# A change to a kernel

A Trainium2 kernel in raw Bass. Each change is traced through the code before it is run; then its result is given, and at the end why.

## The inputs

From the reference program:

~~~python
kernel_name = 'mk_hybrid_d1_jaxref_r4_6315c4'
~~~

The reference program's inputs, by name, type and shape:

~~~text
L0_attn_a_x: float32 [8, 1024, 256]
L0_attn_a_w_attn: float32 [256, 768]
L0_attn_a_b_attn: float32 [768]
L0_attn_a_w_proj: float32 [256, 256]
L0_attn_a_b_proj: float32 [256]
L0_attn_b_x_r: float32 [256]
L0_attn_b_x_w: float32 [256]
L0_attn_b_x_k: float32 [256]
L0_attn_b_x_v: float32 [256]
L0_attn_b_x_a: float32 [256]
L0_attn_b_x_g: float32 [256]
L0_attn_b_k_k: float32 [256]
L0_attn_b_k_a: float32 [256]
L0_attn_b_r_k: float32 [16, 16]
L0_attn_b_W_r: float32 [256, 256]
L0_attn_b_W_k: float32 [256, 256]
L0_attn_b_W_v: float32 [256, 256]
L0_attn_b_W_o: float32 [256, 256]
L0_attn_b_w_lora_a: float32 [256, 64]
L0_attn_b_w_lora_b: float32 [64, 256]
L0_attn_b_w_lora_bias: float32 [256]
L0_attn_b_a_lora_a: float32 [256, 64]
L0_attn_b_a_lora_b: float32 [64, 256]
L0_attn_b_a_lora_bias: float32 [256]
L0_attn_b_g_lora_a: float32 [256, 128]
L0_attn_b_g_lora_b: float32 [128, 256]
L0_attn_b_g_lora_bias: float32 [256]
L0_attn_b_gn_weight: float32 [256]
L0_attn_b_gn_bias: float32 [256]
L0_ffn_gate_weight: float32 [8, 256]
L0_ffn_ln_gamma: float32 [256]
L0_ffn_ln_beta: float32 [256]
L0_ffn_wi: float32 [8, 256, 1024]
L0_ffn_wo: float32 [8, 1024, 256]
L0_ffn_conf_w1: float32 [128, 256]
L0_ffn_conf_b1: float32 [128]
L0_ffn_conf_w2: float32 [1, 128]
L0_ffn_conf_b2: float32 [1]
L0_ffn_comp_w: float32 [1, 256]
L0_ffn_comp_b: float32 [1]
~~~

## The kernel

This version passes the check below. Parts that the changes do not touch are left out, as marked.

~~~python
from contextlib import ExitStack, contextmanager
import numpy as np
import concourse.bass as bass
from concourse import mybir
F32 = mybir.dt.float32
BF16 = mybir.dt.bfloat16
I32 = mybir.dt.int32
U32 = mybir.dt.uint32
ALU = mybir.AluOpType
ACT = mybir.ActivationFunctionType
AX = mybir.AxisListType
P = 128
BATCH, T, C = 8, 1024, 256
TILES = T // P
NT = BATCH * TILES
KC = C // P
HEADS, D = 16, 16
GROUP = 4
PAD = 32
BANK = 512
# ... lines 21 to 23 left out
class Tally:
    def __init__(self, eng, sem, base=0):
        self.eng, self.sem, self.base, self.n = eng, sem, base, 0
    def up(self, ins):
        self.n += 1
        return ins.then_inc(self.sem, 1)
    def done(self):
        self.eng.wait_ge(self.sem, 1 + self.base + self.n)
    def link(self, ins):
        self.up(ins)
        self.done()
def spread(row, parts=P):
    return bass.AP(tensor=row.tensor, offset=row.offset, ap=[[0, parts], *row.ap])
@contextmanager
def semaphores(nc, prefix):
    made = []
    def sem(name, start=1):
        made.append(nc.alloc_semaphore(name=prefix + name))
        if start:
            nc.gpsimd.sem_inc(made[-1], start)
        return made[-1]
# ... lines 45 to 47 left out
GROUPS = HEADS // GROUP
HALF_TILES = TILES // 2
HALF_HEADS = HEADS // 2
QK_ORDER = (0, 2, 1, 3)
def in_banks(g, tiles):
    for heads in range(0, GROUP, max(GROUP // tiles, 1)):
        yield GROUP * g + heads, max(GROUP // tiles, 1)
def maxima(b, g):
    jobs = []
    for qt in reversed(range(TILES)):
        for chunk, tiles in enumerate([GROUP] * ((qt + 1) // GROUP) + [(qt + 1) % GROUP]):
# ... lines 59 to 61 left out
def weights(b, g, kt):
    jobs = []
    for half in range(2):
        tiles = min(HALF_TILES, (half + 1) * HALF_TILES - kt)
        if tiles > 0:
            jobs += [("weights", (b, h, n, kt, half, tiles)) for h, n in in_banks(g, tiles)]
    return jobs
def values_of(b, g, kt):
    return [("values", (b, g, kt, half)) for half in range(2) if kt < (half + 1) * HALF_TILES]
def halves(stage, *what):
    return [(stage, (*what, half)) for half in range(2)]
def turns(stage, b):
    return [job for c in range(KC) for job in halves(stage, b, c)]
def quarters(stage, b):
    return [(stage, (b, n)) for n in range(4)]
OF_GROUP = len(maxima(0, 0))
OF_BATCH = GROUPS * OF_GROUP
# ... lines 79 to 89 stand in the diff
        extra.setdefault(at, []).extend(jobs)
    def spread_out(at, step, jobs):
        for n, job in enumerate(jobs):
            put(at + n * step, job)
    for b in range(BATCH):
# ... lines 95 to 119 stand in the diff
        for g in range(GROUPS):
            for kt in range(TILES):
                jobs = weights(b, g, kt)
                due = values_of(b, g, kt - 1) if kt else []
                for n, job in enumerate(jobs):
                    plan.append(job)
                    if at < len(beside):
                        plan.append(beside[at])
# ... lines 128 to 133 stand in the diff
        plan += extra[at]
    return plan
SLOT_USER = {"turn_x": "act", "project_qk": "act", "project_v": "dve", "maxima": "dve", "turn_max": "act",
             "weights": "act", "turn_out": "dve", "turn_o": "act", "project_o": "dve"}
ATTENTION_RINGS = {"act": (0, 1, 2), "dve": (3, 4, 5)}
class Plan:
    def __init__(self, jobs, users, rings):
        slots = 1 + max(s for ring in rings.values() for s in ring)
        self.uses, self.place, self.jobs = [0] * slots, {}, []
        taken = {ring: 0 for ring in rings.values()}
        for stage, what in jobs:
# ... lines 145 to 153 left out
class Slots:
    def __init__(self, plan, before, filled, emptied):
        self.plan, self.before, self.filled, self.emptied = plan, before, filled, emptied
    def wait_empty(self, eng, s, use):
        eng.wait_ge(self.emptied[s], 1 + self.before[s] + use)
    def wait_filled(self, eng, s, use):
        eng.wait_ge(self.filled[s], 1 + self.before[s] + use + 1)
    def wait_read(self, eng, *uses, alone=False):
        latest = {}
        for job in uses:
            s, use = self.plan.place[job]
            latest[s] = max(latest.get(s, 0), use + 1)
        for s, use in latest.items():
            eng.wait_ge(self.emptied[s], 1 + self.before[s] + use)
            if alone:
                eng.nop(nofuse=True)
def attention(nc, x_in, w_attn, b_attn, w_proj, b_proj, parts_dram, x_out, slots_drams):
    plan = Plan(attention_plan(), SLOT_USER, ATTENTION_RINGS)
    with ExitStack() as ctx:
        def sb(name, shape, dt=F32):
            return ctx.enter_context(nc.sbuf_tensor("at_" + name, shape, dt))
        sem = ctx.enter_context(semaphores(nc, "at_"))
        slot = [ctx.enter_context(nc.psum_tensor(f"at_slot{s}", [P, BANK], F32)) for s in range(SLOTS)]
        values = ctx.enter_context(nc.psum_tensor("at_values", [P, T], F32))
        w_qkv = sb("w_qkv", [P, KC, 3 * C])
        w_o = sb("w_o", [P, KC, C])
        bias_qk = sb("bias_qk", [P, 2 * KC])
        bias_v = sb("bias_v", [P, C])
        bias_o = sb("bias_o", [P, C])
# ... lines 183 to 186 left out
        x_kept = sb("x_kept", [P, TILES, C])
        o_rows = sb("o_rows", [P, TILES, C])
        stats = sb("stats", [P, TILES, 6])
        mean_var = sb("mean_var", [P, TILES, 2])
        std = sb("std", [P, TILES])
        rstd = sb("rstd", [P, TILES])
        turned = sb("turned", [P, KC, T])
        turned_o = sb("turned_o", [P, KC, T])
        qk = sb("qk", [P, 2, T])
        rest = sb("rest", [P, 2, T])
        parts = sb("parts", [P, 2, 3, T], BF16)
        q_stack = sb("q_stack", [P, HEADS, T], BF16)
        k_stack = sb("k_stack", [P, HEADS, T], BF16)
        v_rows = sb("v_rows", [P, TILES, HEADS, PAD])
# ... lines 201 to 203 left out
        max_rows = sb("max_rows", [3 * GROUP, T], BF16)
        NPROB = 2 * GROUP
        prob = sb("prob", [P, NPROB, T])
        out_t = sb("out_t", [P, T])
# ... lines 208 to 213 stand in the diff
        x_kept_in = sem("x_kept_in")
        start_chain = sem("start_chain")
        heads_chain = sem("heads_chain")
        max_chain = sem("max_chain")
        var_ready = sem("var_ready")
        std_ready = sem("std_ready")
        xn_ready = sem("xn_ready")
        with_bias = sem("with_bias")
        filled = [sem(f"filled{s}") for s in range(SLOTS)]
        emptied = [sem(f"emptied{s}") for s in range(SLOTS)]
        qk_ready = sem("qk_ready")
        rest_ready = sem("rest_ready")
# ... lines 226 to 271 stand in the diff
                    if (stage, what) == of_diagonal[-1]:
                        slots.wait_read(pool, *of_diagonal, alone=True)
                        first = ((h // GROUP) * TILES + kt) * GROUP % NPROB
                        block_of = prob[:, first:first + GROUP, kt * P:(kt + 1) * P]
# ... lines 276 to 285 stand in the diff
                return ap[b * TILES + first:b * TILES + first + n].rearrange("n p c -> p n c")
            def load_x(b):
# ... lines 288 to 358 stand in the diff
                elif stage == "project_qk":
                    b, n, half = what
                    if n == 0:
                        slots.wait_read(pe, *[("turn_x", (b, c, half)) for c in range(KC)])
                    oc = QK_ORDER[n]
# ... lines 364 to 367 left out
                elif stage == "project_v":
                    b, quarter = what
                    for n in range(2):
                        t = 2 * quarter + n
                        for k in range(KC):
                            last = pe.matmul(ps[:, n * C:(n + 1) * C], turned[:, k, t * P:(t + 1) * P],
# ... lines 374 to 381 stand in the diff
                    if diagonal:
                        pe.matmul(by_head[:, :, (tiles - 1) * P:tiles * P], ident_bf[:],
                                  mask_q[:].unsqueeze(1).broadcast_to([P, n, P]), start=True, stop=True)
                    for j in range(n):
# ... lines 386 to 388 left out
                elif stage == "turn_max":
                    b, g = what
                    pe.wait_ge(max_ready, 1 + b * GROUPS + g + 1)
                    of_parts = ps[:].bitcast(BF16)
                    for t in range(TILES):
                        last = pe.transpose(of_parts[0:3 * GROUP, t * P:(t + 1) * P],
                                            max_part[:, t, :, :].rearrange("p k g -> p (k g)"), ident_bf[:])
# ... lines 396 to 402 stand in the diff
                    for j in range(n):
                        last = pe.matmul(by_head[:, j, :], k_stack[0:6 * D + 3, h + j, kt * P:(kt + 1) * P],
                                         q_stack[0:6 * D + 3, h + j, q0:q1], start=True, stop=True)
                elif stage == "values":
                    b, g, kt, half = what
                    if half == kt // HALF_TILES:
# ... lines 409 to 416 stand in the diff
                        n = (g * TILES + kt) * GROUP + j
                        last = pe.matmul(values[PAD * j:PAD * j + PAD, lo:q1],
                                         v_rows[:, kt, GROUP * g + j, :], prob[:, n % NPROB, lo:q1],
                                         start=(kt == 0), stop=(q1 == (kt + 1) * P),
# ... lines 421 to 429 stand in the diff
                elif stage == "turn_o":
                    b, c, half = what
                    if c == 0:
                        slots.wait_read(pe, *[("turn_out", (b, g, half)) for g in range(GROUPS)])
# ... lines 434 to 436 left out
                elif stage == "project_o":
                    b, quarter = what
                    if quarter in (0, 2):
                        slots.wait_read(pe, *[("turn_o", (b, c, quarter // 2)) for c in range(KC)])
                    for n in range(2):
                        t = 2 * quarter + n
                        for k in range(KC):
                            last = pe.matmul(ps[:, n * C:(n + 1) * C], turned_o[:, k, t * P:(t + 1) * P],
                                             w_o[:, k, :], start=(k == 0), stop=(k == KC - 1))
                if s is not None:
# ... lines 447 to 454 stand in the diff
                if stage == "root":
# ... lines 456 to 467 stand in the diff
                slots.wait_filled(act, s, use)
                if stage in ("turn_x", "turn_o"):
                    b, c, half = what
                    dst = turned if stage == "turn_x" else turned_o
                    act.activation(dst[:, c, half * BANK:(half + 1) * BANK], ps[:], ACT.Copy)\
                       .then_inc(emptied[s], 1)
                elif stage == "project_qk":
# ... lines 475 to 496 stand in the diff
                    if (stage, what) == weights(b, h // GROUP, kt)[0]:
                        act.wait_ge(prob_used, 1 + max(b * GROUPS * TILES + at - 1, 0))
                    first = (at * GROUP + h % GROUP) % NPROB
                    q1 = (half + 1) * BANK
                    act.activation(prob[:, first:first + n, q1 - tiles * P:q1],
                                   ps[:, 0:n * tiles * P].rearrange("p (n k) -> p n k", n=n), ACT.Exp)\
# ... lines 503 to 518 stand in the diff
                        in_start.up(dve.bn_aggr(mean_var[:, t, :], stats[:, t, :]))
                    in_start.done()
# ... lines 521 to 548 stand in the diff
                    in_max.link(dve.tensor_copy(max_part[:, :, 0, :], neg_max[:, 0, :, heads]))
                    in_max.link(dve.tensor_tensor(max_rest[:], neg_max[:, 0, :, heads], max_part[:, :, 0, :],
                                                  ALU.subtract))
                    in_max.link(dve.tensor_copy(max_part[:, :, 1, :], max_rest[:]))
                    dve.tensor_tensor(max_part[:, :, 2, :], max_rest[:], max_part[:, :, 1, :],
                                      ALU.subtract).then_inc(max_ready, 1)
                if SLOT_USER.get(stage) != "dve":
                    continue
                ps = slot[s]
# ... lines 558 to 563 stand in the diff
                                      ps[:].rearrange("p (n h d) -> p n h d", n=2, d=D),
                                      bias_v[:].rearrange("p (h d) -> p h d", d=D).unsqueeze(1)
                                      .broadcast_to([P, 2, HEADS, D]), ALU.add).then_inc(emptied[s], 1)
                elif stage == "maxima":
                    b, h, n, qt, chunk, tiles = what
# ... lines 569 to 571 left out
                elif stage == "turn_out":
# ... lines 573 to 576 left out
                    dve.tensor_tensor(
                        o_rows[:, tiles_of, GROUP * D * g:GROUP * D * (g + 1)]
                        .rearrange("p t (h d) -> p t h d", d=D),
                        by_tile[:, :, :, 0:D],
                        inv_sum[:, tiles_of, :].unsqueeze(3).broadcast_to([P, HALF_TILES, GROUP, D]),
# ... lines 582 to 588 stand in the diff
EXPERTS, HIDDEN, CAPACITY = 8, 1024, 512
KEPT = EXPERTS * CAPACITY
HC = HIDDEN // P
ST = CAPACITY // P
ROW = C + 2
WEIGHT_COL, TOKEN_COL = C, C + 1
NOBODY = NT * P
def mixture(nc, n, x_in, gate_w, gamma, beta, w_in, w_out, slots_dram, x_out):
    with ExitStack() as outer:
        def sb(name, shape, dt=F32, ctx=outer):
            return ctx.enter_context(nc.sbuf_tensor(f"f{n}_{name}", shape, dt))
        def psum(ctx, name, shape, dt=F32):
            return ctx.enter_context(nc.psum_tensor(f"f{n}_{name}", shape, dt))
        sem = outer.enter_context(semaphores(nc, f"f{n}_"))
# ... lines 603 to 608 left out
        consts = sem("consts")
# ... lines 610 to 616 left out
        with ExitStack() as ctx:
            XBUFS = 3
# ... lines 619 to 621 left out
            base = [sb(f"base{j}", [P, TILES, C], ctx=ctx) for j in range(2)]
# ... lines 623 to 627 left out
            stats = sb("stats", [P, TILES, 6], ctx=ctx)
            mean_var = sb("mean_var", [P, TILES, 2], ctx=ctx)
            roots = sb("roots", [P, 2, TILES], ctx=ctx)
            std = sb("std", [P, 2, TILES], ctx=ctx)
# ... lines 632 to 642 left out
            before = sb("before", [P, P], BF16, ctx=ctx)
            ones = sb("ones", [P, P], BF16, ctx=ctx)
            order = sb("order", [P, EXPERTS], ctx=ctx)
# ... lines 646 to 648 left out
            first = sb("first", [P, TILES], ctx=ctx)
# ... lines 650 to 658 left out
            x_loaded = [sem(f"x_loaded{j}") for j in range(XBUFS)]
# ... lines 660 to 663 left out
            std_ready = sem("std_ready")
# ... lines 665 to 685 left out
            def _(sp):
                def load_x(b):
                    sp.dma_start(x[b % XBUFS][:], x_in[b * TILES:(b + 1) * TILES].rearrange("n p c -> p n c"))\
                      .then_inc(x_loaded[b % XBUFS], 16)
# ... lines 690 to 711 left out
            def _(pool):
# ... lines 713 to 719 left out
                own.up(pool.affine_select(out=ident[:], in_=ident[:], compare_op=ALU.not_equal, fill=1.0, base=0,
                                          pattern=[[-1, P]], channel_multiplier=1))
                own.up(pool.affine_select(out=before[:], in_=before[:], compare_op=ALU.is_gt, fill=0.0, base=0,
                                          pattern=[[1, P]], channel_multiplier=-1))
# ... lines 724 to 745 left out
            def _(pe):
# ... lines 747 to 755 left out
                pe.wait_ge(consts, 1 + 8)
# ... lines 757 to 782 left out
            def _(act):
# ... lines 784 to 788 left out
                for b in range(BATCH):
# ... lines 790 to 792 left out
                    act.activation(std[:], roots[:], ACT.Sqrt).then_inc(std_ready, 1)
# ... lines 794 to 803 left out
                    for k in range(KC):
                        act.wait_ge(turn_ready, 1 + b * KC + k + 1)
                        act.activation(turned[:, k, :], ps_turn[k][:], ACT.Copy).then_inc(turned_ready, 1)
                weigh(BATCH - 1)
            @block.vector
            def _(dve):
                own = Tally(dve, chain)
                wide = [P, TILES, EXPERTS]
                def normalise(b):
                    j = b % 2
                    src = x[b % XBUFS]
                    dve.wait_ge(x_loaded[b % XBUFS], 1 + 16 * (b // XBUFS + 1))
# ... lines 816 to 823 left out
                    dve.tensor_scalar(roots[:, 1, :], mean_var[:, :, 1], 1.0 + LN_EPS, LN_EPS * LN_EPS,
                                      ALU.mult, ALU.add).then_inc(var_ready, 1)
# ... lines 826 to 829 left out
                    dve.wait_ge(std_ready, 1 + b + 1)
# ... lines 831 to 841 left out
                def choose(b):
# ... lines 843 to 846 left out
                    dve.tensor_tensor(logits[:], ps_gate[j][:],
                                      gate_bias[:].unsqueeze(1).broadcast_to(wide), ALU.add).then_inc(logits_ready, 1)
# ... lines 849 to 851 left out
                    dve.tensor_tensor(work[:], logits[:], tops_wide, ALU.subtract).then_inc(shifted, 1)
# ... lines 853 to 865 left out
                def weight_of(b):
# ... lines 867 to 870 left out
                    dve.reciprocal(tok[b % TBUFS][:, :, WEIGHT_COL], total[:]).then_inc(weighed, 1)
                def route(b):
# ... lines 873 to 881 left out
                    dve.scalar_tensor_tensor(out=send_to[b % TBUFS][:], in0=over[:], scalar=float(KEPT), in1=place[:],
                                             op0=ALU.add, op1=ALU.add).then_inc(routed, 1)
# ... lines 884 to 1047 left out
PAIRS = SPAN // 2
# ... lines 1049 to 1051 left out
def recurrence(nc, packed, o_out):
    with ExitStack() as ctx:
        def sb(name, shape, dt=F32):
            return ctx.enter_context(nc.sbuf_tensor("sc_" + name, shape, dt))
        def psum(name, shape):
            return ctx.enter_context(nc.psum_tensor("sc_" + name, shape, F32))
        sem = ctx.enter_context(semaphores(nc, "sc_"))
# ... lines 1059 to 1080 left out
        OPS = 6
# ... lines 1082 to 1091 left out
        consts = sem("consts")
# ... lines 1093 to 1343 left out
PREPARE_SLOTS = 4
# ... lines 1345 to 1349 left out
    halves = lambda stage: [(stage, 0), (stage, 1)]
# ... lines 1351 to 1355 left out
def prepare(nc, x_in, mixes, k_k, k_a, r_k, weights, w_a, w_b, w_bias, a_a, a_b, a_bias, g_a, g_b, g_bias,
# ... lines 1357 to 1359 left out
    with ExitStack() as ctx:
        def sb(name, shape, dt=F32):
            return ctx.enter_context(nc.sbuf_tensor("pr_" + name, shape, dt))
        sem = ctx.enter_context(semaphores(nc, "pr_"))
# ... lines 1364 to 1374 left out
        stats = sb("stats", [P, TILES, 6])
        mean_var = sb("mean_var", [P, TILES, 2])
        std = sb("std", [P, TILES])
        rstd = sb("rstd", [P, TILES])
# ... lines 1379 to 1398 left out
        consts = sem("consts")
        x_loaded = sem("x_loaded")
        var_ready = sem("var_ready")
        std_ready = sem("std_ready")
        xn_ready = sem("xn_ready")
# ... lines 1404 to 1448 left out
            def load_x(f):
                sp.wait_ge(xn_ready, 1 + f * TILES)
                sp.nop(nofuse=True)
                sp.dma_start(x[:], x_in[bass.ds(f * TILES, TILES)].rearrange("n p c -> p n c"))\
                  .then_inc(x_loaded, 16)
# ... lines 1454 to 1707 left out
        sem = ctx.enter_context(semaphores(nc, "fi_"))
# ... lines 1709 to 1722 left out
        consts = sem("consts")
# ... lines 1724 to 1729 left out
        std_ready = sem("std_ready")
        normed = sem("normed")
        with_bias = sem("with_bias")
# ... lines 1733 to 1738 left out
        stored = [sem(f"stored{k}") for k in range(2)]
# ... lines 1740 to 1753 left out
            def load_x(i, k):
                sp.dma_start(x[k][:], x_in[bass.ds((i * 2 + k) * TILES, TILES)].rearrange("n p c -> p n c"))\
                  .then_inc(x_ready[k], 16)
# ... lines 1757 to 1876 left out
    slots = [dram(f"slots{n}", (KEPT, ROW)) for n in range(2)]
# ... lines 1878 to 1911 left out
~~~

## The check

Each version is built for the chip and then run in the instruction-level simulator with its race detector on. The run must end, and the outputs must be finite and agree with the reference within bounds. A version can fail by a data race, a semaphore race, a deadlock, NaN or inf, wrong values, a read of memory that it has not written, or a refusal by the build. The simulator fills memory that was never written with NaN and refuses most reads of bytes that still belong to an earlier tile.

## Change 1, to the kernel above

~~~diff
--- before.py
+++ after.py
@@ -79,11 +79,15 @@
 LEAD = 18
 def attention_plan():
     ahead = [job for b in range(BATCH) for g in range(GROUPS) for job in maxima(b, g)]
-    plan = [("stats", 0), ("root", 0), ("normalise", 0), *turns("turn_x", 0)]
+    plan = [*[("stats", (0, n)) for n in range(4)], ("moments", 0), ("root", 0),
+            *[("normalise", (0, n)) for n in range(4)], *turns("turn_x", 0)]
     for n in range(4):
-        plan += [*halves("project_qk", 0, n), ("split", (0, n)), ("third_part", (0, n))]
-    plan += (ahead[:OF_GROUP] + [("max_parts", (0, 0)), ("turn_max", (0, 0))] + quarters("project_v", 0)
-             + ahead[OF_GROUP:OF_GROUP + LEAD])
+        plan += [*halves("project_qk", 0, n), *halves("split", 0, n), *halves("third_part", 0, n),
+                 ("store_parts", (0, n))]
+        if n % 2:
+            plan += [("load_stack", (0, n - 1)), ("load_stack", (0, n))]
+    plan += [("load_x", 1), *ahead[:OF_GROUP], ("max_parts", (0, 0)), ("turn_max", (0, 0)), *quarters("project_v", 0),
+             ("clear", 0), ("load_kept", 0), *ahead[OF_GROUP:OF_GROUP + LEAD]]
     beside = ahead[OF_GROUP + LEAD:]
     extra = {}
     def put(at, *jobs):
@@ -95,25 +99,35 @@
         first, end = b * OF_BATCH, (b + 1) * OF_BATCH
         for g in range(GROUPS):
             done = first + (g + 1) * OF_GROUP
-            put(done + 3, *values_of(b, g, TILES - 1), ("copy_out", (b, g)))
-            spread_out(done + 8, 3, halves("turn_out", b, g))
+            put(done + 3, *values_of(b, g, TILES - 1), ("copy_out", (b, g, 1)))
+            put(done + 8, ("turn_out", (b, g, 1)))
             if b or g:
                 made = first + g * OF_GROUP - 1 - LEAD
                 put(made, ("max_parts", (b, g)))
                 put(made + 5, ("turn_max", (b, g)))
-        put(first + 70, ("keep", b))
+        spread_out(first + 60, 2, [("keep", (b, t)) for t in range(TILES)])
         spread_out(end + 14, 2, turns("turn_o", b))
         spread_out(end + 24, 3, quarters("project_o", b))
+        put(end + 32, ("store_out", (b, 0)))
+        put(end + 38, ("store_out", (b, 1)))
         if b + 1 < BATCH:
-            put(first + 9, ("stats", b + 1))
-            put(first + 15, ("root", b + 1))
-            put(first + 18, ("normalise", b + 1))
+            put(end + 48, ("load_kept", b + 1))
+            spread_out(first + 9, 1, [("stats", (b + 1, n)) for n in range(4)])
+            put(first + 14, ("moments", b + 1))
+            put(first + 17, ("root", b + 1))
+            spread_out(first + 20, 2, [("normalise", (b + 1, n)) for n in range(4)])
             spread_out(first + OF_GROUP, 2, turns("turn_x", b + 1))
+            if b + 2 < BATCH:
+                put(first + OF_GROUP + 10, ("load_x", b + 2))
             for n in range(4):
                 at = first + (1 + n // 2) * OF_GROUP + 11 + 13 * (n % 2)
                 spread_out(at, 3, halves("project_qk", b + 1, n))
-                put(at + 6, ("split", (b + 1, n)))
-                put(at + 10, ("third_part", (b + 1, n)))
+                spread_out(at + 5, 2, halves("split", b + 1, n))
+                spread_out(at + 9, 2, halves("third_part", b + 1, n))
+                put(at + 12, ("store_parts", (b + 1, n)))
+            for q, at in enumerate((first + 2 * OF_GROUP + 3, first + 2 * OF_GROUP + 4,
+                                    first + 3 * OF_GROUP + 4, end + 1)):
+                put(at, ("load_stack", (b + 1, q)))
             spread_out(end + 4, 1, quarters("project_v", b + 1))
     at = 0
     for b in range(BATCH):
@@ -128,6 +142,10 @@
                     plan += extra.pop(at, [])
                     if due and n >= len(jobs) // 2:
                         plan.append(due.pop(0))
+                        if kt == HALF_TILES and not due:
+                            plan.append(("copy_out", (b, g, 0)))
+                    if kt == HALF_TILES + 1 and n == 0:
+                        plan.append(("turn_out", (b, g, 0)))
                     at += 1
                 plan += due
     for at in sorted(extra):
@@ -208,6 +226,8 @@
         inv_sum = sb("inv_sum", [P, TILES, GROUP])
         no_row = sb("no_row", [P, ROW])
         consts = sem("consts")
+        padded = sem("padded")
+        w_qkv_in = sem("w_qkv_in")
         w_in = sem("w_in")
         bias_ready = sem("bias_ready")
         x_loaded = sem("x_loaded")
@@ -226,46 +246,51 @@
         part2_ready = sem("part2_ready")
         part3_ready = sem("part3_ready")
         parts_out = [sem(f"parts_out{k}") for k in range(2)]
-        stacked = [sem(f"stacked{k}") for k in range(2)]
+        stacked = [sem(f"stacked{q}") for q in range(4)]
         max_ready = sem("max_ready")
         max_stacked = sem("max_stacked")
         causal = sem("causal")
         prob_used = sem("prob_used")
-        out_t_ready = sem("out_t_ready")
+        half_used = sem("half_used")
+        out_t_ready = [sem(f"out_t_ready{half}") for half in range(2)]
         stored = sem("stored")
         no_row_made = sem("no_row_made")
         slots_cleared = sem("slots_cleared")
         ctx.enter_context(nc.allow_non_contiguous_dma(reason="bias columns"))
         nc.all_engine_barrier()
         block = ctx.enter_context(nc.Block())
-        STACK_DMAS = 2 * 6
+        STACK_DMAS = 6
         slots = Slots(plan, [0] * SLOTS, filled, emptied)
         @block.gpsimd
         def _(pool):
             own = Tally(pool, consts)
-            pool.memset(no_row[:, 0:TOKEN_COL], 0.0).then_inc(no_row_made, 1)
-            pool.iota(no_row[:, TOKEN_COL:ROW].bitcast(I32), pattern=[[0, 1]], base=NOBODY, channel_multiplier=0)\
-                .then_inc(no_row_made, 1)
             own.up(pool.memset(ident[:], 0.0))
             own.up(pool.memset(mask_q[:], 0.0))
-            own.up(pool.memset(v_rows[:], 0.0))
-            own.up(pool.memset(k_stack[:], 1.0))
             own.done()
             own.up(pool.affine_select(out=ident[:], in_=ident[:], compare_op=ALU.not_equal, fill=1.0, base=0,
                                       pattern=[[-1, P]], channel_multiplier=1))
             own.up(pool.affine_select(out=mask_q[:], in_=mask_q[:], compare_op=ALU.is_ge, fill=MASKED, base=0,
                                       pattern=[[-1, P]], channel_multiplier=1))
-            own.up(pool.memset(v_rows[:, :, :, D], 1.0))
             own.done()
             own.up(pool.tensor_copy(ident_bf[:], ident[:]))
-            assert own.n == 8
-            pool.wait_ge(w_in, 1 + 16 * 5)
+            assert own.n == 5
+            own = Tally(pool, padded)
+            own.up(pool.memset(k_stack[:], 1.0))
+            own.up(pool.memset(v_rows[:], 0.0))
+            own.done()
+            own.up(pool.memset(v_rows[:, :, :, D], 1.0))
+            assert own.n == 3
+            pool.memset(no_row[:, 0:TOKEN_COL], 0.0).then_inc(no_row_made, 1)
+            pool.iota(no_row[:, TOKEN_COL:ROW].bitcast(I32), pattern=[[0, 1]], base=NOBODY, channel_multiplier=0)\
+                .then_inc(no_row_made, 1)
+            pool.wait_ge(w_in, 1 + 16 * 3)
             for stage, what, s, use in plan.jobs:
                 if stage == "split":
-                    b, n = what
-                    pool.wait_ge(rest_ready, 1 + b * 4 + n + 1)
+                    b, n, half = what
+                    t = slice(half * BANK, (half + 1) * BANK)
+                    pool.wait_ge(rest_ready, 1 + (b * 4 + n) * 2 + half + 1)
                     pool.nop(nofuse=True)
-                    pool.tensor_copy(parts[:, n % 2, 1, :], rest[:, n % 2, :]).then_inc(part2_ready, 1)
+                    pool.tensor_copy(parts[:, n % 2, 1, t], rest[:, n % 2, t]).then_inc(part2_ready, 1)
                 elif stage == "weights":
                     b, h, n, kt, half, tiles = what
                     of_diagonal = [job for job in weights(b, h // GROUP, kt) if job[1][4] == kt // HALF_TILES]
@@ -276,10 +301,11 @@
                         pool.affine_select(out=block_of, in_=block_of, compare_op=ALU.is_ge, fill=0.0, base=0,
                                            pattern=[[0, GROUP], [1, P]], channel_multiplier=-1).then_inc(causal, 1)
                 elif stage == "keep":
-                    pool.wait_ge(x_kept_in, 1 + (what + 1) * 16)
-                    pool.tensor_tensor(x_kept[:], x_kept[:],
-                                       bias_o[:].unsqueeze(1).broadcast_to([P, TILES, C]), ALU.add)\
-                        .then_inc(with_bias, 1)
+                    b, t = what
+                    if t == 0:
+                        pool.wait_ge(x_kept_in, 1 + (b + 1) * 16)
+                        pool.nop(nofuse=True)
+                    pool.tensor_tensor(x_kept[:, t, :], x_kept[:, t, :], bias_o[:], ALU.add).then_inc(with_bias, 1)
         @block.sync
         def _(sp):
             def rows(ap, b, first=0, n=TILES):
@@ -288,71 +314,90 @@
                 if b:
                     slots.wait_read(sp, *turns("turn_x", b - 1), alone=True)
                 sp.dma_start(x[:], rows(x_in, b)).then_inc(x_loaded, 16)
-            def load_stack(b, half):
+            def store_parts(b, n):
+                sp.wait_ge(part3_ready, 1 + (b * 4 + n + 1) * 2)
+                sp.nop(nofuse=True)
+                for q in (n // 2 * 2, n // 2 * 2 + 1):
+                    sp.wait_ge(stacked[q], 1 + b * 16 * STACK_DMAS)
+                    sp.nop(nofuse=True)
+                for k in range(3):
+                    sp.dma_start(parts_dram[QK_ORDER[n], k].rearrange("(d h) t -> h d t", d=D),
+                                 parts[:, n % 2, k, :]).then_inc(parts_out[n % 2], 16)
+            def load_stack(b, q):
                 for k in range(2):
-                    sp.wait_ge(parts_out[k], 1 + 16 * (b * 2 + half + 1))
+                    sp.wait_ge(parts_out[k], 1 + 48 * (b * 2 + q // 2 + 1))
                     sp.nop(nofuse=True)
                 if b:
-                    slots.wait_read(sp, weights(b - 1, 2 * half + 1, TILES - 1)[0], alone=True)
-                for stack, oc, order in ((q_stack, half, (0, 0, 0, 1, 1, 2)), (k_stack, KC + half, (0, 1, 2, 0, 1, 0))):
-                    for blk, k in enumerate(order):
-                        sp.dma_start(stack[blk * D:(blk + 1) * D, half * HALF_HEADS:(half + 1) * HALF_HEADS, :],
-                                     parts_dram[oc, k].rearrange("(h d) t -> d h t", d=D)).then_inc(stacked[half], 16)
-            def store_parts(b, n):
-                sp.wait_ge(part3_ready, 1 + b * 4 + n + 1)
+                    slots.wait_read(sp, weights(b - 1, q, TILES - 1)[-1], alone=True)
+                heads = slice(q * GROUP, (q + 1) * GROUP)
+                of_half = slice(q % 2 * GROUP, (q % 2 + 1) * GROUP)
+                for stack, oc, same in ((q_stack, q // 2, True), (k_stack, KC + q // 2, False)):
+                    by_head = parts_dram[oc].rearrange("k (d h) t -> k d h t", d=D)[:, :, of_half, :]\
+                        .rearrange("k d h t -> k d (h t)")
+                    for blk, part, n in ((0, 0, 3), (3, 1, 2), (5, 2, 1)):
+                        if same:
+                            src = by_head[part]
+                            src = bass.AP(tensor=src.tensor, offset=src.offset, ap=[[0, n], *src.ap])
+                        else:
+                            src = by_head[0:n]
+                        sp.dma_start(stack[blk * D:(blk + n) * D, heads, :], src).then_inc(stacked[q], 16)
+            def stack_maxima(b, g):
+                slots.wait_read(sp, ("turn_max", (b, g)), alone=True)
+                sp.dma_start(q_stack[6 * D:6 * D + 3, GROUP * g:GROUP * g + GROUP, :], max_rows[:])\
+                  .then_inc(max_stacked, 16)
+            def clear_slots():
+                sp.wait_ge(no_row_made, 1 + 2)
                 sp.nop(nofuse=True)
-                sp.wait_ge(stacked[n // 2], 1 + b * 16 * STACK_DMAS)
-                sp.nop(nofuse=True)
-                sp.dma_start(parts_dram[QK_ORDER[n]].rearrange("k p t -> p k t"), parts[:, n % 2, :, :])\
-                  .then_inc(parts_out[n % 2], 16)
-            def store_out(b):
-                for half in range(2):
-                    slots.wait_read(sp, ("project_o", (b, 2 * half)), ("project_o", (b, 2 * half + 1)), alone=True)
-                    sp.dma_start(rows(x_out, b, half * HALF_TILES, HALF_TILES),
-                                 x_kept[:, half * HALF_TILES:(half + 1) * HALF_TILES, :]).then_inc(stored, 16)
-            load_x(0)
-            sp.dma_start(w_qkv[:], w_attn.rearrange("(k p) n -> p k n", p=P)).then_inc(w_in, 16)
-            sp.dma_start(w_o[:], w_proj.rearrange("(k p) n -> p k n", p=P)).then_inc(w_in, 16)
-            sp.dma_start(bias_qk[:], b_attn[0:2 * C].rearrange("(k p) -> p k", p=P)).then_inc(w_in, 16)
-            sp.dma_start(bias_v[:], spread(b_attn[2 * C:3 * C])).then_inc(w_in, 16)
-            sp.dma_start(bias_o[:], spread(b_proj)).then_inc(w_in, 16)
-            sp.wait_ge(consts, 1 + 4)
-            for b in range(BATCH):
-                for n in range(2):
-                    store_parts(b, n)
-                load_stack(b, 0)
-                for n in range(2, 4):
-                    store_parts(b, n)
-                if b + 1 < BATCH:
-                    load_x(b + 1)
-                load_stack(b, 1)
-                if b == 0:
-                    sp.wait_ge(no_row_made, 1 + 2)
-                    sp.nop(nofuse=True)
-                    for dram in slots_drams:
-                        sp.dma_start(dram.rearrange("(p r) c -> p r c", p=P),
-                                     no_row[:].unsqueeze(1).broadcast_to([P, KEPT // P, ROW]))\
-                          .then_inc(slots_cleared, 16)
-                else:
-                    store_out(b - 1)
+                for dram in slots_drams:
+                    sp.dma_start(dram.rearrange("(p r) c -> p r c", p=P),
+                                 no_row[:].unsqueeze(1).broadcast_to([P, KEPT // P, ROW])).then_inc(slots_cleared, 16)
+            def store_out(b, half):
+                slots.wait_read(sp, ("project_o", (b, 2 * half)), ("project_o", (b, 2 * half + 1)), alone=True)
+                sp.dma_start(rows(x_out, b, half * HALF_TILES, HALF_TILES),
+                             x_kept[:, half * HALF_TILES:(half + 1) * HALF_TILES, :]).then_inc(stored, 16)
+            def load_kept(b):
+                if b:
                     sp.wait_ge(stored, 1 + b * 32)
                     sp.nop(nofuse=True)
                 sp.dma_start(x_kept[:], rows(x_in, b)).then_inc(x_kept_in, 16)
-            store_out(BATCH - 1)
+            load_x(0)
+            sp.dma_start(w_qkv[:], w_attn.rearrange("(k p) n -> p k n", p=P)).then_inc(w_qkv_in, 16)
+            sp.dma_start(bias_qk[:], b_attn[0:2 * C].rearrange("(k p) -> p k", p=P)).then_inc(w_qkv_in, 16)
+            sp.dma_start(bias_v[:], spread(b_attn[2 * C:3 * C])).then_inc(w_in, 16)
+            sp.dma_start(w_o[:], w_proj.rearrange("(k p) n -> p k n", p=P)).then_inc(w_in, 16)
+            sp.dma_start(bias_o[:], spread(b_proj)).then_inc(w_in, 16)
+            sp.wait_ge(padded, 1 + 1)
+            sp.nop(nofuse=True)
+            for stage, what, s, use in plan.jobs:
+                if stage == "load_x":
+                    load_x(what)
+                elif stage == "store_parts":
+                    store_parts(*what)
+                elif stage == "load_stack":
+                    load_stack(*what)
+                elif stage == "turn_max":
+                    stack_maxima(*what)
+                elif stage == "clear":
+                    clear_slots()
+                elif stage == "store_out":
+                    store_out(*what)
+                elif stage == "load_kept":
+                    load_kept(what)
             sp.wait_ge(stored, 1 + 16 * 2 * BATCH)
             sp.wait_ge(slots_cleared, 1 + 16 * len(slots_drams))
         @block.tensor
         def _(pe):
-            pe.wait_ge(consts, 1 + 8)
-            pe.wait_ge(w_in, 1 + 16 * 5)
+            pe.wait_ge(consts, 1 + 5)
+            pe.wait_ge(w_qkv_in, 1 + 16 * 2)
+            pe.wait_ge(w_in, 1 + 16 * 3)
             for stage, what, s, use in plan.jobs:
                 if s is not None:
                     ps = slot[s]
                     slots.wait_empty(pe, s, use)
                 if stage == "turn_x":
                     b, c, half = what
-                    if (c, half) == (0, 0):
-                        pe.wait_ge(xn_ready, 1 + (b + 1) * TILES)
+                    if c == 0:
+                        pe.wait_ge(xn_ready, 1 + b * TILES + (half + 1) * HALF_TILES)
                     for n in range(HALF_TILES):
                         last = pe.transpose(ps[:, n * P:(n + 1) * P],
                                             x[:, half * HALF_TILES + n, c * P:(c + 1) * P], ident[:])
@@ -374,8 +419,8 @@
                                              w_qkv[:, k, 2 * C:3 * C], start=(k == 0), stop=(k == KC - 1))
                 elif stage == "maxima":
                     b, h, n, qt, chunk, tiles = what
-                    if h % HALF_HEADS == 0 and qt == TILES - 1 and chunk == 0:
-                        pe.wait_ge(stacked[h // HALF_HEADS], 1 + (b + 1) * 16 * STACK_DMAS)
+                    if h % GROUP == 0 and qt == TILES - 1 and chunk == 0:
+                        pe.wait_ge(stacked[h // GROUP], 1 + (b + 1) * 16 * STACK_DMAS)
                     by_head = ps[:, 0:n * tiles * P].rearrange("p (n k) -> p n k", n=n)
                     k0 = chunk * BANK
                     diagonal = k0 + tiles * P == (qt + 1) * P
@@ -396,7 +441,8 @@
                 elif stage == "weights":
                     b, h, n, kt, half, tiles = what
                     if h % GROUP == 0 and kt == 0 and half == 0:
-                        pe.wait_ge(max_stacked, 1 + (b * GROUPS + h // GROUP + 1) * 48)
+                        pe.wait_ge(padded, 1 + 3)
+                        pe.wait_ge(max_stacked, 1 + (b * GROUPS + h // GROUP + 1) * 16)
                     by_head = ps[:, 0:n * tiles * P].rearrange("p (n k) -> p n k", n=n)
                     q1 = (half + 1) * BANK
                     q0 = q1 - tiles * P
@@ -409,8 +455,8 @@
                         pe.wait_ge(causal, 1 + (b * GROUPS + g) * TILES + kt + 1)
                     else:
                         slots.wait_read(pe, *[job for job in weights(b, g, kt) if job[1][4] == half])
-                    if kt == 0 and half == 0:
-                        pe.wait_ge(out_t_ready, 1 + b * GROUPS + g)
+                    if kt == 0:
+                        pe.wait_ge(out_t_ready[half], 1 + b * GROUPS + g)
                     q1 = (half + 1) * BANK
                     lo = max(half * BANK, kt * P)
                     for j in range(GROUP):
@@ -421,9 +467,11 @@
                                          tile_position=(0, PAD * j))
                     if half == 1:
                         last.then_inc(prob_used, 1)
+                    elif kt == HALF_TILES - 1:
+                        last.then_inc(half_used, 1)
                 elif stage == "turn_out":
                     b, g, half = what
-                    pe.wait_ge(out_t_ready, 1 + b * GROUPS + g + 1)
+                    pe.wait_ge(out_t_ready[half], 1 + b * GROUPS + g + 1)
                     for n in range(HALF_TILES):
                         t = half * HALF_TILES + n
                         last = pe.transpose(ps[:, n * P:(n + 1) * P], out_t[:, t * P:(t + 1) * P], ident[:])
@@ -447,8 +495,7 @@
                     last.then_inc(filled[s], 1)
         @block.scalar
         def _(act):
-            act.wait_ge(w_in, 1 + 16 * 5)
-            act.wait_ge(consts, 1 + 8)
+            act.wait_ge(w_qkv_in, 1 + 16 * 2)
             act.activation(bias_qk[:, 0:KC], bias_qk[:, 0:KC], ACT.Copy, scale=D ** -0.5).then_inc(bias_ready, 1)
             act.wait_ge(bias_ready, 1 + 1)
             for stage, what, s, use in plan.jobs:
@@ -456,12 +503,16 @@
                     act.wait_ge(var_ready, 1 + what + 1)
                     act.activation(std[:], mean_var[:, :, 1], ACT.Sqrt).then_inc(std_ready, 1)
                 elif stage == "copy_out":
-                    b, g = what
-                    act.wait_ge(prob_used, 1 + (b * GROUPS + g + 1) * TILES)
+                    b, g, half = what
+                    if half == 0:
+                        act.wait_ge(half_used, 1 + b * GROUPS + g + 1)
+                    else:
+                        act.wait_ge(prob_used, 1 + (b * GROUPS + g + 1) * TILES)
                     if b or g:
                         before = (b, g - 1) if g else (b - 1, GROUPS - 1)
-                        slots.wait_read(act, *halves("turn_out", *before))
-                    act.activation(out_t[:], values[:], ACT.Copy).then_inc(out_t_ready, 1)
+                        slots.wait_read(act, ("turn_out", (*before, half)))
+                    act.activation(out_t[:, half * BANK:(half + 1) * BANK], values[:, half * BANK:(half + 1) * BANK],
+                                   ACT.Copy).then_inc(out_t_ready[half], 1)
                 if SLOT_USER.get(stage) != "act":
                     continue
                 ps = slot[s]
@@ -475,22 +526,18 @@
                     b, n, half = what
                     k, oc = n % 2, QK_ORDER[n]
                     if half == 0:
-                        act.wait_ge(parts_out[k], 1 + 16 * (b * 2 + n // 2))
+                        act.wait_ge(parts_out[k], 1 + 48 * (b * 2 + n // 2))
                     act.activation(qk[:, k, half * BANK:(half + 1) * BANK], ps[:], ACT.Identity,
                                    bias=bias_qk[:, oc:oc + 1], scale=D ** -0.5 if oc < KC else 1.0)\
                        .then_inc(emptied[s], 1)
-                    if half == 1:
-                        slots.wait_read(act, *halves(stage, b, n))
-                        act.activation(parts[:, k, 0, :], qk[:, k, :], ACT.Copy).then_inc(qk_ready, 1)
+                    slots.wait_read(act, (stage, what))
+                    act.activation(parts[:, k, 0, half * BANK:(half + 1) * BANK],
+                                   qk[:, k, half * BANK:(half + 1) * BANK], ACT.Copy).then_inc(qk_ready, 1)
                 elif stage == "turn_max":
                     b, g = what
-                    act.wait_ge(max_stacked, 1 + (b * GROUPS + g) * 48)
+                    act.wait_ge(max_stacked, 1 + (b * GROUPS + g) * 16)
                     act.activation(max_rows[:], ps[:].bitcast(BF16)[0:3 * GROUP, 0:T], ACT.Copy)\
                        .then_inc(emptied[s], 1)
-                    slots.wait_read(act, (stage, what))
-                    for k in range(3):
-                        act.dma_start(q_stack[6 * D + k:6 * D + k + 1, GROUP * g:GROUP * g + GROUP, :],
-                                      max_rows[GROUP * k:GROUP * k + GROUP, :]).then_inc(max_stacked, 16)
                 elif stage == "weights":
                     b, h, n, kt, half, tiles = what
                     at = (h // GROUP) * TILES + kt
@@ -503,16 +550,17 @@
                        .then_inc(emptied[s], 1)
         @block.vector
         def _(dve):
-            dve.wait_ge(consts, 1 + 8)
-            dve.wait_ge(w_in, 1 + 16 * 5)
             in_start = Tally(dve, start_chain)
             in_heads = Tally(dve, heads_chain)
             in_max = Tally(dve, max_chain)
             for stage, what, s, use in plan.jobs:
                 if stage == "stats":
-                    dve.wait_ge(x_loaded, 1 + (what + 1) * 16)
-                    for t in range(TILES):
+                    b, n = what
+                    if n == 0:
+                        dve.wait_ge(x_loaded, 1 + (b + 1) * 16)
+                    for t in (2 * n, 2 * n + 1):
                         in_start.up(dve.bn_stats(stats[:, t, :], x[:, t, :]))
+                elif stage == "moments":
                     in_start.done()
                     dve.nop(nofuse=True)
                     for t in range(TILES):
@@ -521,28 +569,30 @@
                     dve.tensor_scalar(mean_var[:, :, 1], mean_var[:, :, 1], LN_EPS, None, ALU.add)\
                        .then_inc(var_ready, 1)
                 elif stage == "normalise":
-                    dve.wait_ge(std_ready, 1 + what + 1)
-                    in_start.link(dve.reciprocal(rstd[:], std[:]))
-                    for t in range(TILES):
+                    b, n = what
+                    if n == 0:
+                        dve.wait_ge(std_ready, 1 + b + 1)
+                        in_start.link(dve.reciprocal(rstd[:], std[:]))
+                    for t in (2 * n, 2 * n + 1):
                         dve.tensor_scalar(x[:, t, :], x[:, t, :], mean_var[:, t, 0:1], rstd[:, t:t + 1],
                                           ALU.subtract, ALU.mult).then_inc(xn_ready, 1)
                 elif stage == "split":
-                    b, n = what
-                    k = n % 2
-                    dve.wait_ge(qk_ready, 1 + b * 4 + n + 1)
-                    dve.tensor_tensor(rest[:, k, :], qk[:, k, :], parts[:, k, 0, :], ALU.subtract)\
+                    b, n, half = what
+                    k, t = n % 2, slice(half * BANK, (half + 1) * BANK)
+                    dve.wait_ge(qk_ready, 1 + (b * 4 + n) * 2 + half + 1)
+                    dve.tensor_tensor(rest[:, k, t], qk[:, k, t], parts[:, k, 0, t], ALU.subtract)\
                        .then_inc(rest_ready, 1)
                 elif stage == "third_part":
-                    b, n = what
-                    k = n % 2
-                    dve.wait_ge(part2_ready, 1 + b * 4 + n + 1)
-                    dve.tensor_tensor(parts[:, k, 2, :], rest[:, k, :], parts[:, k, 1, :], ALU.subtract)\
+                    b, n, half = what
+                    k, t = n % 2, slice(half * BANK, (half + 1) * BANK)
+                    dve.wait_ge(part2_ready, 1 + (b * 4 + n) * 2 + half + 1)
+                    dve.tensor_tensor(parts[:, k, 2, t], rest[:, k, t], parts[:, k, 1, t], ALU.subtract)\
                        .then_inc(part3_ready, 1)
                 elif stage == "max_parts":
                     b, g = what
                     heads = slice(GROUP * g, GROUP * g + GROUP)
                     slots.wait_read(dve, *maxima(b, g))
-                    dve.wait_ge(max_stacked, 1 + (b * GROUPS + g) * 48)
+                    dve.wait_ge(max_stacked, 1 + (b * GROUPS + g) * 16)
                     late = slice(HALF_TILES, TILES)
                     in_max.link(dve.tensor_tensor(neg_max[:, 0, late, heads], neg_max[:, 0, late, heads],
                                                   neg_max[:, 1, late, heads], ALU.min))
@@ -558,6 +608,9 @@
                 slots.wait_filled(dve, s, use)
                 if stage == "project_v":
                     b, quarter = what
+                    if b == 0 and quarter == 0:
+                        dve.wait_ge(padded, 1 + 3)
+                        dve.wait_ge(w_in, 1 + 16 * 3)
                     if b:
                         dve.wait_ge(prob_used, 1 + b * GROUPS * TILES)
                     dve.tensor_tensor(v_rows[:, 2 * quarter:2 * quarter + 2, :, 0:D],
@@ -582,7 +635,7 @@
                         ALU.mult).then_inc(emptied[s], 1)
                 elif stage == "project_o":
                     b, quarter = what
-                    dve.wait_ge(with_bias, 1 + b + 1)
+                    dve.wait_ge(with_bias, 1 + b * TILES + 2 * quarter + 2)
                     tiles_of = x_kept[:, 2 * quarter:2 * quarter + 2, :]
                     dve.tensor_tensor(tiles_of, ps[:].rearrange("p (n c) -> p n c", c=C), tiles_of, ALU.add)\
                        .then_inc(emptied[s], 1)
~~~

### Trace

1. The diff in order.
 - Plan: stats, normalise, split and third_part become smaller jobs. New jobs are moments, store_parts, load_stack, load_x, clear, load_kept and store_out. copy_out and turn_out run per half.
 - Semaphores: padded, w_qkv_in, half_used, stacked[4] and out_t_ready[2]. STACK_DMAS goes from 12 to 6.
 - Pool: memsets reordered between consts and padded; split by half; keep by tile.
 - SP: driven by the plan. parts_dram is written in "(d h)" row order, the stacks load with 3 blocks each, and the maxima load as one DMA.
 - PE, ACT, DVE: waits and slices follow.

2. Constants. Pool's consts count is ident memset, mask memset, two affine_selects and a copy: 5, matching `assert own.n == 5` and PE's `1 + 5`. padded counts k_stack (1), v_rows (2), and the D column (3). `own.done()` after two makes the ones column follow the zeros. SP waits `padded, 1 + 1`. Increment 1 could come from k_stack or v_rows, both issued with no wait between them. Does one engine's order settle it? The Trainium skill's PSUM page says GpSimd queues are strict FIFO, but its GPSIMD page warns that cores run on independently; an instruction's semaphore fires only when all eight cores are done. k_stack is issued first, and each core finishes its share of it before v_rows, so the first increment belongs to k_stack. The old code likewise waited 1 + 4 with k_stack fourth. This closes.

3. Weight loads. w_qkv_in receives w_qkv and bias_qk, 2 × 16, and all waiters use 32. w_in receives bias_v, w_o and bias_o, 48; PE, Pool and DVE wait 48. Full sums only. ACT scales bias_qk after w_qkv_in. The old ACT and DVE consts waits vanish: ACT reads slots filled by PE, which waited; DVE reads x after x_loaded, and writes v_rows after padded 3. Apart from Pool, which makes them, mask_q and ident are PE operands only in the printed lines. Any left-out max step also follows PE fills.

4. Stats and moments. stats (b, n) ups bn_stats twice, four jobs give 8, and moments does `in_start.done()`. LEAD spacing puts stats at first+9..12, moments 14, root 17, normalise 20, 22, 24, 26. Is stats for b+1 on DVE before normalise of b finishes reading mean_var? Moments' `in_start.done()` waits for the bn_stats of b+1, which DVE issues after the last tensor_scalar of b, so the reads of mean_var and rstd by b are complete before either is rewritten; writers of std wait on var_ready. The same-buffer ordering is as before. normalise: n==0 links reciprocal, then 2 tiles per job; xn_ready rises 8 per batch. turn_x c==0 half 0 waits `b*8+4`, half 1 `b*8+8`. `turns` yields c0 half0, c0 half1, c1 half0, so c1 jobs follow both.

5. load_x(b) waits the turn_x reads of b-1, hence x is free. In the plan load_x(b+2) is put at first+OF_GROUP+10, after turn_x(b+1), spread at +0,2,4,6. load_x(1) stands after the turn_x(0) jobs. stats(1) is at 9, after it. For b+2, stats come in the next batch. Orders agree, so SP is not asked for a later thing first.

6. Split by halves. ACT, project_qk half h: copies PSUM to qk, waits that emptied, copies to parts part 0 and increments qk_ready: 2 per n. DVE waits `(b*4+n)*2+half+1`. Pool, DVE third_part and SP `(b*4+n+1)*2` agree. qk[k] is rewritten by n+2: ACT half 0 waits parts_out[k] ≥ 48*(b*2+n//2). For n=2, b=0: 48, the three DMAs of n=0. Those wait on part3 of n=0, which follows the reads of qk and rest, so both halves are covered.
 Does plan order keep store_parts ahead? at = first+(1+n//2)*OF_GROUP+11+13*(n%2); store_parts at +12, next n at +13; n=2 is a group later. That holds.
 At b=0, store_parts(0) comes after third_part, then n=1, stored, then load_stack 0 and 1; project_qk n=2 needs only parts_out[0].

7. store_parts waits `stacked[q] ≥ 1 + b*96` for both quarters: all loads of batch b-1 from parts_dram. load_stack for q=3 of batch b+1 sits at end+1; the next batch's store_parts is later. stacked[q] receives exactly 6 per batch, and the next batch's increments cannot begin before store_parts, so counts are exact. parts_out[k] for load_stack: 48*(b*2+q//2+1). b=0, q=0: 48 each from n=0 and n=1. b=0, q=2: 96. Can n=2 DMAs (parts_out[0]) mix with n=0 completions when the count 48 is awaited? ACT rewrites parts for n=2 only after 48, so n=0's three are complete.
 Load_stack positions for b+1: q0 at 2·G+3, n=1 store at G+11+13+12=G+36. n=3 store lies at 2G+36; q2 at 3G+4. OF_GROUP: maxima per group: qt 0..7 tiles give in_banks counts. tiles=1: range(0,4,4)=1 job; 2: 2; 3: step max(1,1)=4 jobs; 4: 4. tiles=0 is presumably skipped. Sum: qt0 1, qt1 2, qt2 4, qt3 4, qt4 5, qt5 6, qt6 8, qt7 8 = 38. So G+36 < 2G+3, and 2G+36 < 3G+4. Good.

8. load_stack overwriting. It waits weights(b-1,q,7)[-1] read by ACT. For b+1, q=0 at first+2G+3, group 0 of batch b must have its weights planned earlier. Weights per group: kt 0: half0 tiles 4 → 4 jobs, half1 4 → 4; kt1: 3→4, 4→4; kt2: 2, 4; kt3: 1, 4; kt4..7: 4,4,2,1. Total 8+8+6+5+4+4+2+1=38. So weights group g ends at (g+1)·38. q=0 ends at 38 < 79; q=1 ends at 76 < 80; q=2 ends at 114 < 118; q=3 ends at 152, placed at end+1 = 153. Good. Maxima for (b+1, g) must come after the loads: the beside index runs ahead by G+LEAD = 56, so beside at position `at` is ahead[at+56]. Batch b+1's group 0 begins at ahead index 152+first, at = first+96; load_stack q0 at 79, q1's maxima at first+134 with load at 80; q2's at first+172 with load at 118; q3's at first+210, load at 153. SP's loads precede. Do maxima reads of q_stack of batch b precede? All q's maxima of b precede its weights, and PE is in order.

9. q_stack maxima rows. The block order of `q_stack[96:99]` from max_rows `[12, T]`: dst walks (3, 4, T); source (12, T), row k*4+g. Flattening agrees: row k, head g. The shapes differ, `[3,4,1024]` against `[12,1024]`, yet the removed code already paired `[1,4,T]` with `[4,T]`. Equal element count, walked in order. stack_maxima waits turn_max emptied by ACT. max_stacked 16 per group; all waits use 16. Overwriting q_stack rows 96..98 of group g by batch b+1 needs weights(b, g) done: load_stack(b+1, g) waited those earlier on SP. Good.

10. Head order. parts_dram "(d h)": row d*8+h must hold head h, dim d of that half. store_parts writes DRAM `(d h) -> h d t`, source partitions 0..127 as p = h*16+d. h d t flattened against the partition gives row d*8+h. Dst shape [8,16,1024], source [128,1024]. load_stack's `k (d h) t -> k d h t` at of_half, then `(h t)` merged: h stride T, contiguous. q: `by_head[part]` shape [16, 4096], repeated n. Dst [n*16, 4, 1024]. Old order q (0,0,0,1,1,2): blocks 0..2 part 0, 3..4 part 1, 5 part 2. k (0,1,2,0,1,0): same. The trap of one descriptor per element does not arise.

11. Does DMA order cover a broadcast source? The Trainium skill's DMA page allows a source to repeat; an outermost count of 3 only narrows the engines. The completion still reaches 16.

12. values. `prob_used` rises with half 1 only, per kt: 8 per group. half_used at kt 3 half 0: 1 per group. For kt=3 half 0 is that half's last. Is the half-0 prob read covered by prob_used? values_of order half 0 then half 1 on PE, completing in order. values PSUM is [P, 1024] = two banks, one per half; copy_out half 0 reads bank 0 while PE writes bank 1. Quadrant conflicts do not arise. Next group's kt 0 half 0 waits out_t_ready[0] ≥ b*4+g. Placement: copy_out half 0 is appended at kt 4 when due empties. For kt=4 due = values_of(3), two entries, jobs 4: popped at n=2 and 3, empty at n=3, so it is emitted once. turn_out half 0 at kt 5 n 0. `plan += due` leaves nothing at kt=4.
 inv_sum/o_rows by half in turn_out are DVE's own.

13. copy_out half 1 at done+3 and turn_out half 1 at done+8; turn_out half 0 of the next group at about 28 into it. turn_o at end+14 follows turn_out half 1 at end+8. copy_out waits the previous turn_out of the same half, earlier in the plan. turn_o(b) at end+20 still reads o_rows before turn_out(b+1, 0, 0) near end+30.

14. keep. Eight jobs at first+60..74; load_kept(b+1) at end+48, which is first(b+1)+48, before 60. store_out at end+32 and +38, project_o at end+24,27,30,33: store_out(b,0) needs quarters 0,1 (27); half 1 needs 33 < 38. load_kept waits stored b*32. SP at load_kept blocks until stores land; between lie nothing circular. with_bias waits b*8+2*quarter+2, right for tiles in order. Does Pool completion order hold? x_kept tiles disjoint, each count full; FIFO per core. PE's turn_max position: `made+5`; SP's stack_maxima follows in plan order, and weights for that group lie later: made = first+g*38-19, so max stacking at -14. For SP no earlier entry waits on those weights: load_stack q3 at end+1 waits weights already issued; turn_max(b+1,0) at end-14 precedes it and waits only its own turn.

15. load_stack at end+1 waits ACT's last weights; PE's turn_max etc. go on. clear waits no_row_made 2, from Pool early, before its w_in wait. Order: Pool reaches it unconditionally. x_kept at b=0: load_kept(0) unguarded, keep waits 16.

16. Weighing. Counts, plan order and head layout all agree. The riskiest accesses are the early half copy of values and the re-laid parts_dram reads; `half_used` and the `parts_out` 48 waits close them. Small residue: left-out job placement and builder shape matching for the merged DMA. The forecast is a pass.

Verdict before the run: it passes the check (chance of passing: 77 in 100).

### Result

The version passed the check.

## Why change 1 passed

A near version failed with a semaphore race:

~~~text
SemaphoreRace: Activation (I-12850) waits for semaphore $102 at_w_in >= 33, which can be met by SP (I-1795) (incremented it to 17), SP (I-1796) (incremented it to 33) and also by SP (I-1798) (incremented it to 65), SP (I-1799) (incremented it to 81): on hardware the wait may pass after either.
~~~

From that version to this one (the hunks that bear on the fault; one other is left out):

~~~diff
--- before.py
+++ after.py
@@ -228,4 +228,5 @@
         consts = sem("consts")
         padded = sem("padded")
+        w_qkv_in = sem("w_qkv_in")
         w_in = sem("w_in")
         bias_ready = sem("bias_ready")
@@ -283,5 +284,5 @@
             pool.iota(no_row[:, TOKEN_COL:ROW].bitcast(I32), pattern=[[0, 1]], base=NOBODY, channel_multiplier=0)\
                 .then_inc(no_row_made, 1)
-            pool.wait_ge(w_in, 1 + 16 * 5)
+            pool.wait_ge(w_in, 1 + 16 * 3)
             for stage, what, s, use in plan.jobs:
                 if stage == "split":
@@ -360,6 +362,6 @@
                 sp.dma_start(x_kept[:], rows(x_in, b)).then_inc(x_kept_in, 16)
             load_x(0)
-            sp.dma_start(w_qkv[:], w_attn.rearrange("(k p) n -> p k n", p=P)).then_inc(w_in, 16)
-            sp.dma_start(bias_qk[:], b_attn[0:2 * C].rearrange("(k p) -> p k", p=P)).then_inc(w_in, 16)
+            sp.dma_start(w_qkv[:], w_attn.rearrange("(k p) n -> p k n", p=P)).then_inc(w_qkv_in, 16)
+            sp.dma_start(bias_qk[:], b_attn[0:2 * C].rearrange("(k p) -> p k", p=P)).then_inc(w_qkv_in, 16)
             sp.dma_start(bias_v[:], spread(b_attn[2 * C:3 * C])).then_inc(w_in, 16)
             sp.dma_start(w_o[:], w_proj.rearrange("(k p) n -> p k n", p=P)).then_inc(w_in, 16)
@@ -387,5 +389,6 @@
         def _(pe):
             pe.wait_ge(consts, 1 + 5)
-            pe.wait_ge(w_in, 1 + 16 * 5)
+            pe.wait_ge(w_qkv_in, 1 + 16 * 2)
+            pe.wait_ge(w_in, 1 + 16 * 3)
             for stage, what, s, use in plan.jobs:
                 if s is not None:
@@ -493,5 +496,5 @@
         @block.scalar
         def _(act):
-            act.wait_ge(w_in, 1 + 16 * 2)
+            act.wait_ge(w_qkv_in, 1 + 16 * 2)
             act.activation(bias_qk[:, 0:KC], bias_qk[:, 0:KC], ACT.Copy, scale=D ** -0.5).then_inc(bias_ready, 1)
             act.wait_ge(bias_ready, 1 + 1)
@@ -608,5 +611,5 @@
                     if b == 0 and quarter == 0:
                         dve.wait_ge(padded, 1 + 3)
-                        dve.wait_ge(w_in, 1 + 16 * 5)
+                        dve.wait_ge(w_in, 1 + 16 * 3)
                     if b:
                         dve.wait_ge(prob_used, 1 + b * GROUPS * TILES)
~~~

The easiest place to break was the early start of ACT. It now scales `bias_qk` without waiting for all five start-up loads, so its wait must count in full the two loads on its semaphore. `act.wait_ge(w_qkv_in, 1 + 16 * 2)` does this: only the `w_qkv` and `bias_qk` DMAs carry `.then_inc(w_qkv_in, 16)`, so 33 is that semaphore's full sum. `bias_v`, `w_o` and `bias_o` raise `w_in`, and its waiters ask for all three with `1 + 16 * 3`.

The near version put all five DMAs on `w_in`, and ACT waited for `1 + 16 * 2`, the printed `at_w_in >= 33`. The message says 33 can be met by SP I-1795 and I-1796, and also by I-1798 and I-1799. The first two are likely the `w_qkv` and `bias_qk` loads, and the others later loads.

The rule comes from the message, and the Trainium skill's DMA page agrees: the writes of DMAs in flight together are not ordered with one another, and a partial count shared by several in flight does not show which has landed. On a chip, the near version could scale a `bias_qk` not yet loaded; not run. In the kernel before the change every waiter asked for `1 + 16 * 5`, the full sum, which protected it.

The trace in hindsight. The forecast was right. Step 3 decided it: it counts two DMAs on `w_qkv_in` and three on `w_in`, and notes "Full sums only", the very point on which the near version failed.

Step 4 is false in "LEAD spacing puts stats at first+9..12": the code has `spread_out(first + 9, 1, ...)`, and `LEAD` does not enter. Step 13 is false in "about 28 into it": the jobs before kt 5 are 8+8+6+5+4 = 31; the order after turn_o at end+20 still holds.

Step 16 ranks the early half copy of `values` and the `parts_dram` reads as riskiest, which the near run does not test. Steps 3, 7 and 12 rest partly on left-out lines. The pass settles, for the simulator, step 2's first-increment doubt, step 9's shape pairing and step 16's residue.

To carry over. When a change lets an engine start after only some of several DMAs, check that its wait counts all of those DMAs in full, and that every other increment of the semaphore is ordered after the wait or after the counted increments; a partial count of DMAs in flight together does not say which have landed.
